# A change to a kernel

A Trainium2 kernel in raw Bass for eight cores. Each change is traced through the code before it is run; then its result is given, and at the end why.

## The inputs

From the reference program:

~~~python
kernel_name = 'mk_seq_postln_d1_jaxref_1024_720e92'
def setup_inputs(seed: int = 0):
    np.random.seed(seed)
    _w = jnp.asarray
    def _L0_attn_setup():
        import jax, jax.numpy as jnp
        import numpy as np
        EPS_LAM = 1e-08
        LN_EPS = 1e-05
        def _linear_recurrence(lam, values):
            B, T, D = values.shape
            a = jnp.broadcast_to(lam[None, None, :], (B, T, D))
            def combine(e1, e2):
                a1, b1 = e1
                a2, b2 = e2
                return (a1 * a2, a2 * b1 + b2)
            _, h = jax.lax.associative_scan(combine, (a, values), axis=1)
            return h
        key = jax.random.key(seed)
        ks = jax.random.split(key, 8)
        B, T, D = (8, 8192, 1024)
        x = jax.random.normal(ks[0], (B, T, D), dtype=jnp.float32)
        log_lambda_raw = jax.random.normal(ks[1], (D,), dtype=jnp.float32) * 0.5 - 1.0
        Wb = jax.random.normal(ks[2], (D, D), dtype=jnp.float32) / np.sqrt(D)
        bb = jnp.zeros((D,), dtype=jnp.float32)
        Wc = jax.random.normal(ks[3], (D, D), dtype=jnp.float32) / np.sqrt(D)
        bc = jnp.zeros((D,), dtype=jnp.float32)
        gamma = jnp.ones((D,), dtype=jnp.float32)
        beta = jnp.zeros((D,), dtype=jnp.float32)
        return {'x': x, 'log_lambda_raw': log_lambda_raw, 'Wb': Wb, 'bb': bb, 'Wc': Wc, 'bc': bc, 'gamma': gamma, 'beta': beta}
    _L0_attn_in = _L0_attn_setup()
    def _L0_ffn_setup():
        import jax, jax.numpy as jnp
        import numpy as np
        INT8_MAX = 127.0
        def _absmax_scale(x, axes):
            amax = jnp.max(jnp.abs(x), axis=axes, keepdims=True)
            return jnp.maximum(amax, 1e-12) / INT8_MAX
        key = jax.random.key(seed)
        k1, k2 = jax.random.split(key)
        lhs = jax.random.normal(k1, (4, 8192, 1024), dtype=jnp.float32)
        rhs = jax.random.normal(k2, (1024, 1024), dtype=jnp.float32)
        return {'lhs': lhs, 'rhs': rhs}
    _L0_ffn_in = _L0_ffn_setup()
    _d = {
        "L0_attn_x": _L0_attn_in["x"],
        "L0_attn_log_lambda_raw": _L0_attn_in["log_lambda_raw"],
        "L0_attn_Wb": _L0_attn_in["Wb"],
        "L0_attn_bb": _L0_attn_in["bb"],
        "L0_attn_Wc": _L0_attn_in["Wc"],
        "L0_attn_bc": _L0_attn_in["bc"],
        "L0_attn_gamma": _L0_attn_in["gamma"],
        "L0_attn_beta": _L0_attn_in["beta"],
        "L0_ffn_rhs": _L0_ffn_in["rhs"],
    }
    _x0 = _d["L0_attn_x"]
    _d["L0_attn_x"] = jax.random.normal(jax.random.fold_in(jax.random.key(seed), 1), (8, 8192, 1024), dtype=_x0.dtype)
    del _x0
    return _d
~~~

## The kernel

This version passes the check below.

~~~python
import contextlib
import numpy as np
import concourse.bass as bass
import concourse.mybir as mybir
from concourse.bass_utils import run_bass_kernel_spmd
F32 = mybir.dt.float32
BF16 = mybir.dt.bfloat16
AF = mybir.ActivationFunctionType
OP = mybir.AluOpType
AX = mybir.AxisListType
C23 = 12582912.0
C52 = 6755399441055744.0
LN_EPS = 1e-5
D = 1024
NDT = D // 128
CT = 256
def build_nc(T=8192):
    NT = T // 128
    NCH = T // CT
    NH = 2 * NCH
    nc = bass.Bass("TRN2", target_bir_lowering=False)
    xd = nc.dram_tensor("x", [T, D], F32, kind="ExternalInput")
    xTd = nc.dram_tensor("xT", [NH, 128, 4 * CT], F32, kind="ExternalInput")
    wbTd = nc.dram_tensor("wbT", [4, 128, NDT * 256], F32, kind="ExternalInput")
    wcTd = nc.dram_tensor("wcT", [D, D], F32, kind="ExternalInput")
    rhsTd = nc.dram_tensor("rhsT", [D, D], F32, kind="ExternalInput")
    lrd = nc.dram_tensor("lraw", [128, NDT], F32, kind="ExternalInput")
    bbd = nc.dram_tensor("bb", [128, NDT], F32, kind="ExternalInput")
    bcd = nc.dram_tensor("bc", [D], F32, kind="ExternalInput")
    gad = nc.dram_tensor("gamma", [D], F32, kind="ExternalInput")
    bed = nc.dram_tensor("beta", [D], F32, kind="ExternalInput")
    yd = nc.dram_tensor("y", [T, D], F32, kind="ExternalOutput")
    with contextlib.ExitStack() as stk:
        E = stk.enter_context
        def sbt(name, shape, dt=F32):
            return E(nc.sbuf_tensor(name, shape, dt))
        def sems(names):
            return [E(nc.semaphore(n)) for n in names.split()]
        wbh = sbt("wbh", [128, NDT * D], BF16)
        wbl = sbt("wbl", [128, NDT * D], BF16)
        wsh = sbt("wsh", [128, 7 * 4 * 512], BF16)
        wsl = sbt("wsl", [128, 7 * 4 * 512], BF16)
        qrs = sbt("qrs", [128, NDT * D], BF16)
        gam = sbt("gam", [128, D])
        bet = sbt("bet", [128, D])
        bcr = sbt("bcr", [128, D])
        csr = sbt("csr", [128, D])
        XT = [sbt(f"XT{i}", [128, 4 * CT]) for i in range(2)]
        xh = sbt("xh", [128, NDT * CT], BF16)
        xl = sbt("xl", [128, NDT * CT], BF16)
        gS = sbt("gS", [128, NDT * CT])
        car = sbt("car", [128, NDT])
        Sb = [sbt(f"Sb{i}", [128, 512]) for i in range(2)]
        ah = sbt("ah", [128, 7 * 512], BF16)
        al = sbt("al", [128, 7 * 512], BF16)
        pool = sbt("pool", [128, 8 * D])
        qb = [sbt(f"qb{i}", [128, D], BF16) for i in range(2)]
        qT = [sbt(f"qT{i}", [128, D], BF16) for i in range(2)]
        junk = sbt("junk", [128, D], BF16)
        idf = sbt("idf", [128, 128])
        small = sbt("small", [128, 64])
        stats = [sbt(f"stats{p}", [128, 32]) for p in range(4)]
        def pl(i, n=1):
            return pool[:, i * D:(i + n) * D]
        X = [pl(0), pl(1)]
        Z = [pl(2), pl(3), pl(4), pl(5)]
        Tb, Aq = pl(6), pl(7)
        def xrow(i):
            return X[i % 2] if i < NT - 2 else XT[i % 2][:]
        ST = [pl(2 * n, 2) for n in range(4)]
        RS = [csr[:], Z[2], Z[3], Tb, Aq, csr[:], Z[2], Z[3]]
        WT = [qrs[:].bitcast(F32)[:, i * 2048:(i + 1) * 2048] for i in range(2)]
        G = gS[:].rearrange("p (k t) -> p k t", k=NDT)
        def gq(tile, half):
            return G[:, half * 4:half * 4 + 4, tile * 128:tile * 128 + 128]
        def blocks(t):
            return t.rearrange("p (k t) -> p k t", k=4)
        def piece(w, r):
            return blocks(w[:, r * 512:(r + 1) * 512])
        PSRC = [gq(0, 0), blocks(Sb[0][:]), gq(0, 1), blocks(Sb[1][:]), gq(0, 1), gq(1, 0), gq(1, 1)]
        WP = [2, 4, 0, 5, 1, 3, 6]
        def wcomb(w, m, k):
            return w[:, (m * 4 + k) * 512:(m * 4 + k + 1) * 512]
        def wcombs(w, m0, m1, k):
            return w[:].rearrange("p (m k f) -> p m k f", m=7, k=4)[:, m0:m1, k, :]
        def col(o, w=1):
            return small[:, o:o + w]
        lamc, omc, bbc, nbb, csc, ics = (col(8 * j, 8) for j in range(6))
        wS, wN, cxc, i127, eps, chi, clo, ncx = (col(48 + j) for j in range(8))
        u12 = col(56, 4)
        SCI = {nm: j for j, nm in enumerate(
            ("szn0", "szn1", "mu1", "be1", "sq1", "va1", "rs1", "sr1", "mu2", "be2", "sq2", "va2", "rs2",
             "nm2", "am", "sro", "ivs", "sr2", "mu3", "be3", "sq3", "va3", "rs3", "nm3"))}
        def sc(i, nm):
            o = SCI[nm]
            return stats[i % 4][:, o:o + 1]
        ps1 = [E(nc.psum_tensor(f"psa{i}", [128, 512], F32)) for i in range(3)]
        ps2 = [E(nc.psum_tensor(f"psb{i}", [128, 512], F32)) for i in range(3)]
        ps3 = [E(nc.psum_tensor(f"psc{i}", [128, 512], F32)) for i in range(2)]
        ld_lam, ld_bb, ld_g, ld_be, ld_bc = sems("ld_lam ld_bb ld_g ld_be ld_bc")
        ld_wb = sems("ld_wb0 ld_wb1 ld_wb2 ld_wb3 ld_wb4")
        ld_wc = sems("ld_wc0 ld_wc1 ld_wc2 ld_wc3")
        ld_r = sems("ld_r0 ld_r1 ld_r2 ld_r3 ld_r4 ld_r5 ld_r6 ld_r7")
        ld_xT = sems("ld_xT0 ld_xT1")
        ld_x = sems("ld_x0 ld_x1")
        st_y = sems("st_y0 st_y1 st_y2 st_y3")
        g_iota, v_id, v_set, a_lam, v_om, a_wh, v_wl = sems("g_iota v_id v_set a_lam v_om a_wh v_wl")
        a_sc, v_T, a_cr, a_cs, v_cr, v_cs2 = sems("a_sc v_T a_cr a_cs v_cr v_cs2")
        v_bb, p_bc, v_bc = sems("v_bb p_bc v_bc")
        v_mx, v_cs, a_rA, v_rc, a_rq, p_cs, a_csr = sems("v_mx v_cs a_rA v_rc a_rq p_cs a_csr")
        ld_rT = sems("ld_rT0 ld_rT1")
        a_xh, g_xl, p_m1, v_scan, v_car, v_S, a_ph, g_pl = sems("a_xh g_xl p_m1 v_scan v_car v_S a_ph g_pl")
        g_xc, g_xb, p_m2, v_z, v_s1, v_t, a_s1, v_r1 = sems("g_xc g_xb p_m2 v_z v_s1 v_t a_s1 v_r1")
        v_s2, a_s2, a_nm2, a_n2, v_am, a_A, v_q = sems("v_s2 a_s2 a_nm2 a_n2 v_am a_A v_q")
        ld_qT = sems("ld_qT0 ld_qT1")
        p_m3, v_t3, v_r2, v_s3, a_s3, a_nm3, a_y = sems("p_m3 v_t3 v_r2 v_s3 a_s3 a_nm3 a_y")
        def quarter(w, n, k0=0, k1=NDT):
            return w[:].rearrange("p (k f) -> p k f", k=NDT)[:, k0:k1, n * 256:(n + 1) * 256]
        def stq(n, k0=0, k1=NDT):
            return ST[n].rearrange("p (k f) -> p k f", k=NDT)[:, k0:k1, :]
        with nc.Block() as blk:
            @blk.sync
            def _(e):
                def load_xT(m):
                    if m >= 2:
                        e.wait_ge(a_xh, m - 1)
                        e.wait_ge(g_xl, m - 1)
                    e.dma_start(XT[m % 2][:], xTd.ap()[m]).then_inc(ld_xT[m % 2], 16)
                def load_x(i):
                    if i >= NT - 2:
                        e.wait_ge(a_xh, i + 1)
                        e.wait_ge(g_xl, i + 1)
                    elif i >= 2:
                        e.wait_ge(v_r1, i - 1)
                    else:
                        wc_gone(0)
                    e.dma_start(xrow(i), bass.AP(xd, i * 128 * D, [[D, 128], [1, D]])).then_inc(ld_x[i % 2], 16)
                def load_wc(n):
                    e.wait_ge(v_wl, n + 1)
                    e.dma_start(ST[n].rearrange("p (k f) -> p k f", k=2),
                                bass.AP(wcTd, n * 128 * D, [[D, 128], [512 * D, 2], [1, D]])).then_inc(ld_wc[n], 16)
                def wc_gone(n):
                    e.wait_ge(a_cr, 2 * n + 2)
                    e.wait_ge(v_T, 4 * n + 4)
                    e.wait_ge(v_cr, 2 * n + 2)
                def load_r(j):
                    if 1 <= j < 5:
                        wc_gone(2 + (j - 1) // 2)
                    elif j >= 5:
                        e.wait_ge(a_rq, j - 4)
                    e.dma_start(RS[j], bass.AP(rhsTd, j * 128 * D, [[D, 128], [1, D]])).then_inc(ld_r[j], 16)
                def turn_r(j):
                    if j == 0:
                        e.wait_ge(a_cs, 4)
                        e.wait_ge(v_cs2, 4)
                    e.wait_ge(a_rq, j + 1)
                    e.dma_start_transpose(qrs[:].rearrange("p (k f) -> p k f", k=NDT)[:, :, j * 128:(j + 1) * 128],
                                          qT[j % 2][:]).then_inc(ld_rT[j % 2], 16)
                def turn_q(i):
                    if i >= 2:
                        e.wait_ge(p_m3, 2 * (i - 2) + 2)
                    else:
                        e.wait_ge(ld_rT[i], 64)
                    e.wait_ge(v_q, i + 1)
                    e.dma_start_transpose(qT[i % 2][:].rearrange("p (k f) -> p k f", k=NDT),
                                          qb[i % 2][:]).then_inc(ld_qT[i % 2], 16)
                def store_y(i):
                    e.wait_ge(a_y, i + 1)
                    e.dma_start(bass.AP(yd, i * 128 * D, [[D, 128], [1, D]]), Z[i % 4]).then_inc(st_y[i % 4], 16)
                load_xT(0)
                e.dma_start(ST[0][:, 0:1024], wbTd.ap()[0, :, 0:1024]).then_inc(ld_wb[0], 16)
                e.dma_start(ST[0][:, 1024:2048], wbTd.ap()[0, :, 1024:2048]).then_inc(ld_wb[4], 16)
                load_xT(1)
                for n in range(1, 4):
                    e.dma_start(ST[n], wbTd.ap()[n]).then_inc(ld_wb[n], 16)
                load_xT(2)
                load_xT(3)
                for n in range(4):
                    load_wc(n)
                load_r(0)
                load_xT(4)
                load_xT(5)
                e.dma_start(bcr[:], bass.AP(bcd, 0, [[0, 128], [1, D]])).then_inc(ld_bc, 16)
                load_x(0)
                e.dma_start(bet[:], bass.AP(bed, 0, [[0, 128], [1, D]])).then_inc(ld_be, 16)
                load_x(1)
                load_r(1)
                load_r(2)
                load_r(3)
                load_r(4)
                e.dma_start(gam[:], bass.AP(gad, 0, [[0, 128], [1, D]])).then_inc(ld_g, 16)
                for j in range(3):
                    turn_r(j)
                    load_r(5 + j)
                turn_r(3)
                turn_r(4)
                for c in range(NCH - 1):
                    if c > 1:
                        store_y(2 * c - 2)
                    load_x(2 * c + 2)
                    if c == 0:
                        turn_r(5)
                    if c + 3 < NCH:
                        load_xT(2 * c + 6)
                    if c == 0:
                        turn_r(6)
                    if c + 3 < NCH:
                        load_xT(2 * c + 7)
                    if c == 0:
                        turn_r(7)
                    if c == 1:
                        store_y(0)
                    turn_q(2 * c)
                    if c:
                        store_y(2 * c - 1)
                    load_x(2 * c + 3)
                    turn_q(2 * c + 1)
                turn_q(NT - 2)
                store_y(NT - 4)
                turn_q(NT - 1)
                for i in range(NT - 3, NT):
                    store_y(i)
                for r in range(4):
                    e.wait_ge(st_y[r], 16 * (NT // 4))
            @blk.gpsimd
            def _(e):
                e.iota(idf[:], [[1, 128]], channel_multiplier=0,
                       allow_small_or_imprecise_dtypes=True).then_inc(g_iota, 1)
                e.iota(junk[:, 0:128], [[0, 128]], channel_multiplier=1,
                       allow_small_or_imprecise_dtypes=True).then_inc(g_iota, 1)
                def x_lo(m):
                    c, h = m // 2, m % 2
                    e.wait_ge(a_xh, m + 1)
                    if c >= 2:
                        e.wait_ge(p_m1, 4 * c)
                    hi, lo = (ah, al) if c == 0 else (xh, xl)
                    e.tensor_tensor(lo[:, h * 1024:(h + 1) * 1024], XT[m % 2][:],
                                    hi[:, h * 1024:(h + 1) * 1024], OP.subtract).then_inc(g_xl, 1)
                def g_lo(c, r):
                    e.wait_ge(a_ph, 7 * c + r + 1)
                    e.tensor_tensor(piece(al, r), PSRC[r], piece(ah, r), OP.subtract).then_inc(g_pl, 1)
                def x_bc(i):
                    e.wait_ge(ld_x[i % 2], 16 * (i // 2 + 1))
                    if i < 2:
                        e.wait_ge(a_cr, 4)
                        e.wait_ge(v_T, 8)
                        e.wait_ge(v_cr, 4)
                        e.wait_ge(v_bc, 2)
                    elif i < 4:
                        e.wait_ge(a_rq, i + 5)
                    if i >= 4:
                        e.wait_ge(st_y[i % 4], 16 * (i // 4))
                    e.tensor_tensor(Z[i % 4], xrow(i), bcr[:], OP.add).then_inc(g_xc, 1)
                def x_beta(i):
                    e.wait_ge(g_xc, i + 1)
                    if i == 0:
                        e.wait_ge(ld_be, 16)
                    e.tensor_tensor(xrow(i), xrow(i), bet[:], OP.add).then_inc(g_xb, 1)
                for m in range(4):
                    x_lo(m)
                for r in range(7):
                    g_lo(0, r)
                x_bc(0)
                x_bc(1)
                x_beta(0)
                x_beta(1)
                for c in range(NCH - 1):
                    for r in range(3):
                        g_lo(c + 1, r)
                    if c + 2 < NCH:
                        x_lo(2 * c + 4)
                    g_lo(c + 1, 3)
                    g_lo(c + 1, 4)
                    if c + 2 < NCH:
                        x_lo(2 * c + 5)
                    g_lo(c + 1, 5)
                    g_lo(c + 1, 6)
                    for i in (2 * c + 2, 2 * c + 3):
                        x_bc(i)
                        x_beta(i)
            @blk.tensor
            def _(e):
                def mm1(c, g):
                    n = 4 * c + g
                    b = n % 3
                    hi, lo = (ah, al) if c == 0 else (xh, xl)
                    if g == 0:
                        e.wait_ge(a_xh, 2 * c + 1)
                    if n >= 3:
                        e.wait_ge(v_scan, 2 * (n - 3) + 2)
                    idx = 0
                    for t, (wt, xt) in enumerate(((wbh, hi), (wbl, hi), (wbh, lo))):
                        if t == 1 and c == 0:
                            e.wait_ge(v_wl, g + 1)
                        if t == 2 and g == 0:
                            e.wait_ge(g_xl, 2 * c + 2)
                        for kk in range(NDT):
                            if t == 0 and kk % 4 == 0 and c == 0:
                                e.wait_ge(a_wh, 1 + kk // 4 if g == 0 else g + 2)
                            if t == 0 and kk == 4 and g == 0:
                                e.wait_ge(a_xh, 2 * c + 2)
                            for jo in range(2):
                                j = 2 * g + jo
                                ins = e.matmul(ps1[b][:, jo * CT:(jo + 1) * CT],
                                               wt[:, kk * D + j * 128: kk * D + (j + 1) * 128],
                                               xt[:, kk * CT:(kk + 1) * CT],
                                               start=(idx == 0), stop=(idx == 47))
                                idx += 1
                    ins.then_inc(p_m1, 1)
                def bias_row(h):
                    idx = 0
                    for u, m, us in (((qT[0], 2, 2), (qT[1], 0, 4)), ((qT[0], 3, 2), (junk, 1, 6)))[h]:
                        e.wait_ge(v_bb, us)
                        for t, (uo, wt) in enumerate(((0, wsh), (512, wsh), (0, wsl))):
                            for kk in range(4):
                                if m == 2 and t == 0:
                                    e.wait_ge(a_cr, 2 * kk + 2)
                                if m == 2 and t == 2:
                                    e.wait_ge(v_cr, 2 * kk + 1)
                                if m == 0 and t == 2:
                                    e.wait_ge(v_cr, 2 * kk + 2)
                                if m == 3 and t == 0:
                                    e.wait_ge(a_cs, kk + 1)
                                if m == 3 and t == 2:
                                    e.wait_ge(v_cs2, kk + 1)
                                ins = e.matmul(ps3[h][:], u[:, uo + kk * 128:uo + (kk + 1) * 128],
                                               wcomb(wt, m, kk), start=(idx == 0), stop=(idx == 23))
                                idx += 1
                    ins.then_inc(p_bc, 1)
                def scale_row():
                    e.wait_ge(v_cs, 16)
                    e.wait_ge(v_bc, 2)
                    e.wait_ge(v_id, 1)
                    for j in range(NDT):
                        ins = e.transpose(ps3[j // 4][:, (j % 4) * 128:(j % 4 + 1) * 128],
                                          csc[:, j:j + 1].broadcast_to([128, 128]), idf[:])
                    ins.then_inc(p_cs, 1)
                def prod(c, r):
                    bank = ps2[(0, 1, 2, 0, 1, 0, 2)[r]]
                    if c or r >= 3:
                        e.wait_ge(v_z, 8 * c + (-1, -3, 0, 1, 2, 4, 3)[r])
                    e.wait_ge(a_ph, 7 * c + r + 1)
                    idx = 0
                    for t, (gt, wt) in enumerate(((ah, wsh), (ah, wsl), (al, wsh))):
                        if t == 2:
                            e.wait_ge(g_pl, 7 * c + r + 1)
                        for kk in range(4):
                            ins = e.matmul(bank[:], gt[:, r * 512 + kk * 128:r * 512 + (kk + 1) * 128],
                                           wcomb(wt, WP[r], kk),
                                           start=(idx == 0 and r in (0, 1, 2, 6)),
                                           stop=(idx == 11), skip_group_check=True)
                            idx += 1
                    ins.then_inc(p_m2, 1)
                def mm3(i, h, ps=ps3):
                    if i == 0:
                        e.wait_ge(a_csr, h + 1)
                        e.wait_ge(ld_rT[0], 64)
                        e.wait_ge(ld_rT[1], 64)
                    elif i == NT - 2:
                        e.wait_ge(v_scan, 8 * NCH)
                    elif i == NT - 1:
                        e.wait_ge(v_t3, 2 * (i - 2) + h + 1)
                    else:
                        e.wait_ge(v_t3, 2 * (i - 1) + h + 1)
                    e.wait_ge(ld_qT[i % 2], 16 * (i // 2 + 1))
                    for kk in range(NDT):
                        ins = e.matmul(ps[h][:], qT[i % 2][:, kk * 128:(kk + 1) * 128],
                                       qrs[:, kk * D + h * 512: kk * D + (h + 1) * 512],
                                       start=(kk == 0), stop=(kk == NDT - 1))
                    ins.then_inc(p_m3, 1)
                for g in range(4):
                    mm1(0, g)
                for g in range(3):
                    mm1(1, g)
                bias_row(0)
                for c in range(NCH - 1):
                    mm1(c + 1, 3)
                    for r in range(3):
                        prod(c, r)
                        if c == 0 and r == 0:
                            bias_row(1)
                    if c == 1:
                        mm3(0, 0)
                        mm3(0, 1)
                    prod(c, 3)
                    prod(c, 4)
                    if c:
                        mm3(2 * c - 1, 0)
                        mm3(2 * c - 1, 1)
                    prod(c, 5)
                    prod(c, 6)
                    if c + 2 < NCH:
                        mm1(c + 2, 0)
                        mm1(c + 2, 1)
                        if c == 0:
                            scale_row()
                        mm1(c + 2, 2)
                        if c:
                            mm3(2 * c, 0)
                            mm3(2 * c, 1)
                for r in range(5):
                    prod(NCH - 1, r)
                mm3(NT - 4, 0)
                mm3(NT - 4, 1)
                prod(NCH - 1, 5)
                prod(NCH - 1, 6)
                mm3(NT - 3, 0)
                mm3(NT - 3, 1)
                mm3(NT - 2, 0, ps1)
                mm3(NT - 2, 1, ps1)
                mm3(NT - 1, 0)
                mm3(NT - 1, 1)
            @blk.vector
            def _(e):
                def w_lo(n):
                    e.wait_ge(a_wh, n + 2)
                    e.tensor_tensor(quarter(wbl, n), stq(n), quarter(wbh, n), OP.subtract).then_inc(v_wl, 1)
                def wc_sums(n):
                    b, t, om = ST[n], WT[n % 2], omc[:, n:n + 1]
                    e.wait_ge(a_sc, n + 1)
                    if n >= 2:
                        e.wait_ge(a_cs, n - 1)
                        e.wait_ge(v_cs2, n - 1)
                    e.scalar_tensor_tensor(t[:, 0:512], b[:, 512:1024], om, b[:, 1536:2048],
                                           OP.mult, OP.subtract).then_inc(v_T, 1)
                    e.wait_ge(v_T, 4 * n + 1)
                    e.scalar_tensor_tensor(t[:, 1024:1536], b[:, 0:512], om, t[:, 0:512],
                                           OP.mult, OP.subtract).then_inc(v_T, 1)
                    e.wait_ge(v_T, 4 * n + 2)
                    e.tensor_tensor(t[:, 512:1024], b[:, 1536:2048], t[:, 1024:1536], OP.subtract).then_inc(v_T, 1)
                    e.tensor_tensor(t[:, 1536:2048], b[:, 1024:1536], t[:, 1024:1536], OP.subtract).then_inc(v_T, 1)
                def wc_lo_raw(n):
                    e.wait_ge(a_cr, 2 * n + 2)
                    e.scalar_tensor_tensor(wcomb(wsl, 2, n), ST[n][:, 0:512], omc[:, n:n + 1], wcomb(wsh, 2, n),
                                           OP.mult, OP.subtract).then_inc(v_cr, 1)
                    e.tensor_tensor(wcombs(wsl, 0, 2, n), ST[n][:, D:2 * D].rearrange("p (m f) -> p m f", m=2),
                                    wcombs(wsh, 0, 2, n), OP.subtract).then_inc(v_cr, 1)
                def wc_lo_sum(n):
                    e.wait_ge(a_cs, n + 1)
                    e.wait_ge(v_T, 4 * n + 4)
                    e.tensor_tensor(wcombs(wsl, 3, 7, n), WT[n % 2].rearrange("p (m f) -> p m f", m=4),
                                    wcombs(wsh, 3, 7, n), OP.subtract).then_inc(v_cs2, 1)
                def bc_add(h):
                    e.wait_ge(p_bc, h + 1)
                    if h == 0:
                        e.wait_ge(ld_bc, 16)
                    e.tensor_tensor(bcr[:, h * 512:(h + 1) * 512], ps3[h][:],
                                    bcr[:, h * 512:(h + 1) * 512], OP.add).then_inc(v_bc, 1)
                def rhs_max(j):
                    e.wait_ge(ld_r[j], 16)
                    e.tensor_reduce(csc[:, j:j + 1], RS[j], AX.X, OP.max,
                                    apply_absolute_value=True).then_inc(v_mx, 1)
                    e.wait_ge(v_mx, j + 1)
                    e.tensor_scalar(csc[:, j:j + 1], csc[:, j:j + 1], 1e-12, i127, OP.max, OP.mult).then_inc(v_cs, 1)
                    e.wait_ge(v_cs, 2 * j + 1)
                    e.reciprocal(ics[:, j:j + 1], csc[:, j:j + 1]).then_inc(v_cs, 1)
                def rhs_clip(j):
                    e.wait_ge(a_rA, j + 1)
                    e.tensor_scalar(RS[j], RS[j], chi, clo, OP.min, OP.max).then_inc(v_rc, 1)
                def scan(n):
                    c, g = n // 4, n % 4
                    e.wait_ge(p_m1, n + 1)
                    if c:
                        e.wait_ge(a_ph, 7 * c - 1 + g // 2)
                        e.wait_ge(g_pl, 7 * c - 1 + g // 2)
                        e.wait_ge(v_car, c)
                    for jo in range(2):
                        j = 2 * g + jo
                        e.tensor_tensor_scan(gS[:, j * CT:(j + 1) * CT],
                                             lamc[:, j:j + 1].broadcast_to([128, CT]),
                                             ps1[n % 3][:, jo * CT:(jo + 1) * CT],
                                             car[:, j:j + 1] if c else nbb[:, j:j + 1],
                                             OP.mult, OP.add).then_inc(v_scan, 1)
                def carry(c):
                    e.wait_ge(v_scan, 8 * c + 8)
                    e.tensor_copy(car[:].unsqueeze(2), G[:, :, CT - 1:CT]).then_inc(v_car, 1)
                def sum1(c):
                    e.wait_ge(v_scan, 8 * c + 8)
                    e.tensor_tensor(blocks(Sb[0][:]), gq(1, 0), gq(1, 1), OP.add).then_inc(v_S, 1)
                def sum2(c):
                    e.wait_ge(v_S, 4 * c + 1)
                    e.tensor_tensor(blocks(Sb[1][:]), blocks(Sb[0][:]), gq(0, 0), OP.subtract).then_inc(v_S, 1)
                    e.wait_ge(v_car, c + 1)
                    e.tensor_tensor(gq(1, 0), gq(1, 0), gq(0, 0), OP.subtract).then_inc(v_S, 1)
                def sum4(c):
                    e.wait_ge(v_S, 4 * c + 2)
                    e.wait_ge(a_ph, 7 * c + 3)
                    e.wait_ge(g_pl, 7 * c + 3)
                    e.tensor_tensor(gq(0, 1), gq(0, 1), blocks(Sb[1][:]), OP.subtract).then_inc(v_S, 1)
                def evac(c, n):
                    r, bank, tile, half = ((0, 0, 0, 0), (1, 1, 1, 1), (2, 2, 0, 0), (3, 0, 0, 1), (4, 1, 0, 1),
                                           (5, 0, 1, 0), (5, 0, 1, 1), (6, 2, 1, 0))[n]
                    i = 2 * c + tile
                    e.wait_ge(p_m2, 7 * c + r + 1)
                    zh = Z[i % 4][:, half * 512:(half + 1) * 512]
                    if n in (0, 1, 3, 5):
                        e.wait_ge(g_xc, i + 1)
                        e.tensor_tensor(zh, ps2[bank][:], zh, OP.add).then_inc(v_z, 1)
                    else:
                        e.wait_ge(v_z, 8 * c + (0, 0, 1, 0, 4, 0, 2, 6)[n])
                        e.scalar_tensor_tensor(zh, ps2[bank][:], 1.0, zh, OP.mult, OP.add,
                                               accum_out=sc(i, f"szn{half}")).then_inc(v_z, 1)
                def mean_bias(mu, be, vsem, n):
                    e.wait_ge(vsem, n)
                    e.scalar_tensor_tensor(be, mu, mu, eps, OP.mult, OP.subtract, reverse1=True).then_inc(vsem, 1)
                def norm1_t(i):
                    if i == 0:
                        e.wait_ge(a_rq, 4)
                    e.wait_ge(v_z, 8 * (i // 2) + (8 if i % 2 else 5))
                    e.tensor_scalar(sc(i, "mu1"), sc(i, "szn0"), sc(i, "szn1"), -1.0 / D,
                                    OP.add, OP.mult).then_inc(v_s1, 1)
                    mean_bias(sc(i, "mu1"), sc(i, "be1"), v_s1, 2 * i + 1)
                    if i == 0:
                        e.wait_ge(ld_g, 16)
                    e.scalar_tensor_tensor(Tb, Z[i % 4], sc(i, "mu1"), gam[:], OP.add, OP.mult).then_inc(v_t, 1)
                def norm1_r(i):
                    e.wait_ge(v_t, i + 1)
                    e.wait_ge(a_s1, 3 * i + 3)
                    e.wait_ge(g_xb, i + 1)
                    e.scalar_tensor_tensor(Z[i % 4], Tb, sc(i, "rs1"), xrow(i), OP.mult, OP.add,
                                           accum_out=sc(i, "sr1")).then_inc(v_r1, 1)
                    e.wait_ge(v_r1, i + 1)
                    e.tensor_scalar(sc(i, "mu2"), sc(i, "sr1"), -1.0 / D, None, OP.mult).then_inc(v_s2, 1)
                    mean_bias(sc(i, "mu2"), sc(i, "be2"), v_s2, 2 * i + 1)
                def absmax(i):
                    e.wait_ge(a_n2, i + 1)
                    e.tensor_reduce(sc(i, "am"), Z[i % 4], AX.X, OP.max, apply_absolute_value=True).then_inc(v_am, 1)
                    e.wait_ge(v_am, 3 * i + 1)
                    e.tensor_scalar(sc(i, "sro"), sc(i, "am"), 1e-12, i127, OP.max, OP.mult).then_inc(v_am, 1)
                    e.wait_ge(v_am, 3 * i + 2)
                    e.reciprocal(sc(i, "ivs"), sc(i, "sro")).then_inc(v_am, 1)
                def q_round(i):
                    e.wait_ge(a_A, i + 1)
                    if i >= 2:
                        e.wait_ge(ld_qT[i % 2], 16 * (i // 2))
                    e.tensor_scalar(qb[i % 2][:], Aq, cxc, None, OP.subtract).then_inc(v_q, 1)
                def mm3_evac(i, ps=ps3):
                    for h in range(2):
                        e.wait_ge(p_m3, 2 * i + h + 1)
                        if h == 0:
                            e.wait_ge(v_am, 3 * i + 2)
                            e.wait_ge(a_csr, 2)
                        e.scalar_tensor_tensor(Tb[:, h * 512:(h + 1) * 512], ps[h][:], sc(i, "sro"),
                                               csr[:, h * 512:(h + 1) * 512], OP.mult, OP.mult).then_inc(v_t3, 1)
                    e.wait_ge(v_t3, 2 * i + 2)
                    e.wait_ge(a_A, i + 1)
                    e.scalar_tensor_tensor(Z[i % 4], Tb, 1.0, Z[i % 4], OP.mult, OP.add,
                                           accum_out=sc(i, "sr2")).then_inc(v_r2, 1)
                    e.wait_ge(v_r2, i + 1)
                    e.tensor_scalar(sc(i, "mu3"), sc(i, "sr2"), -1.0 / D, None, OP.mult).then_inc(v_s3, 1)
                    mean_bias(sc(i, "mu3"), sc(i, "be3"), v_s3, 2 * i + 1)
                e.memset(wS, 1.0).then_inc(v_set, 1)
                e.memset(i127, 127.0).then_inc(v_set, 1)
                e.memset(eps, LN_EPS).then_inc(v_set, 1)
                e.wait_ge(v_set, 3)
                e.reciprocal(i127, i127).then_inc(v_set, 1)
                e.tensor_scalar(wS, wS, C52, C52, OP.add, OP.subtract).then_inc(v_set, 1)
                e.wait_ge(v_set, 5)
                e.tensor_scalar(wN, wS, -1.0, 1.0, OP.mult, OP.add).then_inc(v_set, 1)
                e.tensor_scalar(cxc, wS, C52, C23, OP.mult, OP.bypass).then_inc(v_set, 1)
                e.wait_ge(v_set, 7)
                e.scalar_tensor_tensor(cxc, wN, C23, cxc, OP.mult, OP.add).then_inc(v_set, 1)
                e.wait_ge(v_set, 8)
                e.tensor_scalar(chi, cxc, 127.0, None, OP.add).then_inc(v_set, 1)
                e.tensor_scalar(clo, cxc, -127.0, None, OP.add).then_inc(v_set, 1)
                e.tensor_scalar(ncx, cxc, -1.0, None, OP.mult).then_inc(v_set, 1)
                e.wait_ge(g_iota, 2)
                e.tensor_tensor(idf[:], idf[:], junk[:, 0:128], OP.is_equal).then_inc(v_id, 1)
                w_lo(0)
                e.wait_ge(a_lam, 1)
                e.tensor_scalar(omc, lamc, -1.0, 1.0, OP.mult, OP.add).then_inc(v_om, 1)
                w_lo(1)
                e.wait_ge(v_om, 1)
                e.tensor_scalar(ics, omc, 1e-30, None, OP.max).then_inc(v_om, 1)
                e.wait_ge(v_om, 2)
                e.reciprocal(ics, ics).then_inc(v_om, 1)
                e.wait_ge(v_om, 3)
                e.wait_ge(ld_bb, 16)
                e.tensor_tensor(bbc, bbc, ics, OP.mult).then_inc(v_om, 1)
                e.wait_ge(v_om, 4)
                e.tensor_scalar(nbb, bbc, -1.0, None, OP.mult).then_inc(v_om, 1)
                e.wait_ge(v_om, 5)
                e.tensor_tensor(u12, bbc[:, 0:4], bbc[:, 4:8], OP.add).then_inc(v_om, 1)
                w_lo(2)
                e.wait_ge(v_om, 6)
                e.wait_ge(v_id, 1)
                e.wait_ge(v_set, 11)
                scan(0)
                w_lo(3)
                scan(1)
                wc_sums(0)
                scan(2)
                scan(3)
                carry(0)
                sum1(0)
                sum2(0)
                for n, (u, dst) in enumerate(((bbc[:, 0:4], qT[0]), (bbc[:, 4:8], qT[1]), (u12, junk))):
                    ub = u.unsqueeze(2).broadcast_to([128, 4, 128])
                    e.tensor_copy(blocks(dst[:, 0:512]), ub).then_inc(v_bb, 1)
                    e.wait_ge(v_bb, 2 * n + 1)
                    e.tensor_tensor(blocks(dst[:, 512:1024]), ub, blocks(dst[:, 0:512]), OP.subtract).then_inc(v_bb, 1)
                wc_lo_raw(0)
                wc_sums(1)
                sum4(0)
                wc_lo_raw(1)
                wc_lo_sum(0)
                scan(4)
                wc_sums(2)
                wc_lo_raw(2)
                wc_lo_sum(1)
                wc_sums(3)
                wc_lo_raw(3)
                scan(5)
                wc_lo_sum(2)
                wc_lo_sum(3)
                rhs_max(0)
                bc_add(0)
                scan(6)
                bc_add(1)
                rhs_max(1)
                scan(7)
                carry(1)
                sum1(1)
                rhs_clip(0)
                evac(0, 0)
                sum2(1)
                rhs_max(2)
                evac(0, 1)
                rhs_clip(1)
                rhs_max(3)
                evac(0, 2)
                rhs_clip(2)
                rhs_max(4)
                evac(0, 3)
                rhs_clip(3)
                sum4(1)
                evac(0, 4)
                norm1_t(0)
                rhs_clip(4)
                norm1_r(0)
                rhs_max(5)
                evac(0, 5)
                evac(0, 6)
                rhs_max(6)
                rhs_clip(5)
                absmax(0)
                evac(0, 7)
                rhs_max(7)
                rhs_clip(6)
                norm1_t(1)
                rhs_clip(7)
                q_round(0)
                norm1_r(1)
                scan(8)
                absmax(1)
                scan(9)
                q_round(1)
                scan(10)
                for c in range(1, NCH - 1):
                    a, b = 2 * c, 2 * c + 1
                    scan(4 * c + 7)
                    carry(c + 1)
                    sum1(c + 1)
                    evac(c, 0)
                    sum2(c + 1)
                    evac(c, 1)
                    evac(c, 2)
                    if c == 1:
                        mm3_evac(0)
                    evac(c, 3)
                    sum4(c + 1)
                    evac(c, 4)
                    norm1_t(a)
                    norm1_r(a)
                    mm3_evac(a - 1)
                    evac(c, 5)
                    evac(c, 6)
                    absmax(a)
                    evac(c, 7)
                    if c + 2 == NCH:
                        break
                    norm1_t(b)
                    q_round(a)
                    norm1_r(b)
                    scan(4 * c + 8)
                    absmax(b)
                    scan(4 * c + 9)
                    q_round(b)
                    scan(4 * c + 10)
                    mm3_evac(a)
                evac(NCH - 1, 0)
                norm1_t(NT - 3)
                q_round(NT - 4)
                evac(NCH - 1, 1)
                norm1_r(NT - 3)
                evac(NCH - 1, 2)
                evac(NCH - 1, 3)
                absmax(NT - 3)
                evac(NCH - 1, 4)
                norm1_t(NT - 2)
                q_round(NT - 3)
                norm1_r(NT - 2)
                mm3_evac(NT - 4)
                evac(NCH - 1, 5)
                evac(NCH - 1, 6)
                evac(NCH - 1, 7)
                absmax(NT - 2)
                norm1_t(NT - 1)
                q_round(NT - 2)
                norm1_r(NT - 1)
                mm3_evac(NT - 3)
                absmax(NT - 1)
                q_round(NT - 1)
                mm3_evac(NT - 2, ps1)
                mm3_evac(NT - 1)
            @blk.scalar
            def _(e):
                def x_hi(m):
                    c, h = m // 2, m % 2
                    e.wait_ge(ld_xT[m % 2], 16 * (m // 2 + 1))
                    if c >= 2:
                        e.wait_ge(p_m1, 4 * c)
                    hi = ah if c == 0 else xh
                    e.copy(hi[:, h * 1024:(h + 1) * 1024], XT[m % 2][:]).then_inc(a_xh, 1)
                def w_hi(n):
                    if n == 0:
                        for k0 in (0, 4):
                            e.wait_ge(ld_wb[k0], 16)
                            e.copy(quarter(wbh, 0, k0, k0 + 4), stq(0, k0, k0 + 4)).then_inc(a_wh, 1)
                    else:
                        e.wait_ge(ld_wb[n], 16)
                        e.copy(quarter(wbh, n), stq(n)).then_inc(a_wh, 1)
                def wc_scale(n):
                    e.wait_ge(ld_wc[n], 16)
                    if n == 0:
                        e.wait_ge(v_om, 1)
                    e.activation(ST[n][:, D:2 * D], ST[n][:, D:2 * D], AF.Copy,
                                 scale=omc[:, n + 4:n + 5]).then_inc(a_sc, 1)
                def wc_hi_raw(n):
                    e.wait_ge(a_sc, n + 1)
                    e.copy(wcombs(wsh, 0, 2, n), ST[n][:, D:2 * D].rearrange("p (m f) -> p m f", m=2)).then_inc(a_cr, 1)
                    e.activation(wcomb(wsh, 2, n), ST[n][:, 0:512], AF.Copy, scale=omc[:, n:n + 1]).then_inc(a_cr, 1)
                def wc_hi_sum(n):
                    e.wait_ge(v_T, 4 * n + 4)
                    e.copy(wcombs(wsh, 3, 7, n), WT[n % 2].rearrange("p (m f) -> p m f", m=4)).then_inc(a_cs, 1)
                def g_hi(c, r):
                    if c:
                        e.wait_ge(p_m2, 7 * (c - 1) + r + 1)
                    elif r == 0:
                        e.wait_ge(p_m1, 4)
                    if r == 0:
                        e.wait_ge(v_scan, 8 * c + 4)
                    elif r in (2, 6):
                        e.wait_ge(v_scan, 8 * c + 8)
                    else:
                        e.wait_ge(v_S, 4 * c + {1: 1, 3: 2, 5: 3, 4: 4}[r])
                    e.copy(piece(ah, r), PSRC[r]).then_inc(a_ph, 1)
                def rhs_A(j):
                    e.wait_ge(v_cs, 2 * j + 2)
                    e.activation(RS[j], RS[j], AF.Identity, bias=cxc, scale=ics[:, j:j + 1]).then_inc(a_rA, 1)
                def rhs_q(j):
                    e.wait_ge(v_rc, j + 1)
                    if j < 2:
                        e.wait_ge(p_bc, 2)
                    else:
                        e.wait_ge(ld_rT[j % 2], 16 * (j // 2))
                    e.activation(qT[j % 2][:], RS[j], AF.Identity, bias=ncx, scale=1.0).then_inc(a_rq, 1)
                def rstd(i, t, vsem, asem):
                    sq, be, va, rs = (sc(i, x + t) for x in ("sq", "be", "va", "rs"))
                    e.wait_ge(asem, 3 * i + 1)
                    e.wait_ge(vsem, 2 * i + 2)
                    e.activation(va, sq, AF.Ln, bias=be, scale=1.0 / D).then_inc(asem, 1)
                    e.wait_ge(asem, 3 * i + 2)
                    e.activation(rs, va, AF.Exp, bias=0.0, scale=-0.5).then_inc(asem, 1)
                def norm1(i):
                    e.wait_ge(v_z, 8 * (i // 2) + (8 if i % 2 else 5))
                    e.activation(junk[:], Z[i % 4], AF.Square, accum_out=sc(i, "sq1")).then_inc(a_s1, 1)
                    rstd(i, "1", v_s1, a_s1)
                def norm2(i):
                    e.wait_ge(v_r1, i + 1)
                    e.activation(junk[:], Z[i % 4], AF.Square, accum_out=sc(i, "sq2")).then_inc(a_s2, 1)
                    rstd(i, "2", v_s2, a_s2)
                    e.wait_ge(a_s2, 3 * i + 3)
                    e.activation(sc(i, "nm2"), sc(i, "mu2"), AF.Copy, scale=sc(i, "rs2")).then_inc(a_nm2, 1)
                    e.wait_ge(a_nm2, i + 1)
                    e.activation(Z[i % 4], Z[i % 4], AF.Identity, bias=sc(i, "nm2"),
                                 scale=sc(i, "rs2")).then_inc(a_n2, 1)
                def scale_q(i):
                    e.wait_ge(a_n2, i + 1)
                    e.wait_ge(v_am, 3 * i + 3)
                    if i:
                        e.wait_ge(v_q, i)
                    else:
                        e.wait_ge(a_rq, 5)
                    e.activation(Aq, Z[i % 4], AF.Identity, bias=cxc, scale=sc(i, "ivs")).then_inc(a_A, 1)
                def norm3(i):
                    e.wait_ge(v_r2, i + 1)
                    e.activation(junk[:], Z[i % 4], AF.Square, accum_out=sc(i, "sq3")).then_inc(a_s3, 1)
                    rstd(i, "3", v_s3, a_s3)
                    e.wait_ge(a_s3, 3 * i + 3)
                    e.activation(sc(i, "nm3"), sc(i, "mu3"), AF.Copy, scale=sc(i, "rs3")).then_inc(a_nm3, 1)
                    e.wait_ge(a_nm3, i + 1)
                    e.activation(Z[i % 4], Z[i % 4], AF.Identity, bias=sc(i, "nm3"),
                                 scale=sc(i, "rs3")).then_inc(a_y, 1)
                e.dma_start(lamc, lrd.ap()).then_inc(ld_lam, 16)
                e.dma_start(bbc, bbd.ap()).then_inc(ld_bb, 16)
                x_hi(0)
                e.wait_ge(ld_lam, 16)
                e.activation(lamc, lamc, AF.Sigmoid).then_inc(a_lam, 1)
                w_hi(0)
                x_hi(1)
                w_hi(1)
                w_hi(2)
                x_hi(2)
                w_hi(3)
                x_hi(3)
                wc_scale(0)
                wc_hi_raw(0)
                wc_scale(1)
                wc_hi_sum(0)
                wc_hi_raw(1)
                for r in range(4):
                    g_hi(0, r)
                wc_scale(2)
                wc_hi_raw(2)
                wc_hi_sum(1)
                for r in range(4, 7):
                    g_hi(0, r)
                wc_scale(3)
                wc_hi_raw(3)
                wc_hi_sum(2)
                wc_hi_sum(3)
                rhs_A(0)
                rhs_A(1)
                x_hi(4)
                x_hi(5)
                g_hi(1, 0)
                rhs_q(0)
                g_hi(1, 1)
                rhs_A(2)
                rhs_q(1)
                g_hi(1, 2)
                rhs_A(3)
                rhs_q(2)
                g_hi(1, 3)
                rhs_A(4)
                rhs_q(3)
                norm1(0)
                g_hi(1, 4)
                rhs_q(4)
                norm2(0)
                rhs_A(5)
                g_hi(1, 5)
                rhs_A(6)
                rhs_q(5)
                scale_q(0)
                g_hi(1, 6)
                rhs_A(7)
                rhs_q(6)
                norm1(1)
                rhs_q(7)
                norm2(1)
                scale_q(1)
                e.wait_ge(p_cs, 1)
                e.wait_ge(a_rq, 6)
                for h in range(2):
                    e.copy(csr[:, h * 512:(h + 1) * 512], ps3[h][:]).then_inc(a_csr, 1)
                for c in range(1, NCH - 1):
                    a, b = 2 * c, 2 * c + 1
                    if c > 1:
                        norm3(a - 2)
                    if c + 2 < NCH:
                        x_hi(2 * c + 4)
                        x_hi(2 * c + 5)
                    for r in range(4):
                        g_hi(c + 1, r)
                    norm1(a)
                    if c == 1:
                        norm3(0)
                    g_hi(c + 1, 4)
                    norm2(a)
                    g_hi(c + 1, 5)
                    scale_q(a)
                    g_hi(c + 1, 6)
                    norm1(b)
                    norm3(a - 1)
                    norm2(b)
                    scale_q(b)
                norm1(NT - 2)
                norm2(NT - 2)
                norm3(NT - 4)
                scale_q(NT - 2)
                norm1(NT - 1)
                norm2(NT - 1)
                norm3(NT - 3)
                scale_q(NT - 1)
                norm3(NT - 2)
                norm3(NT - 1)
    return nc
def kernel(L0_attn_x, L0_attn_log_lambda_raw, L0_attn_Wb, L0_attn_bb,
           L0_attn_Wc, L0_attn_bc, L0_attn_gamma, L0_attn_beta, L0_ffn_rhs):
    B, T, _ = L0_attn_x.shape
    nc = build_nc(T=T)
    nc.finalize()
    def quarters(w):
        return np.ascontiguousarray(np.asarray(w).T.reshape(NDT, 128, 4, 256).transpose(2, 1, 0, 3)).reshape(4, 128, -1)
    def halves(x):
        x = x.reshape(T // CT, CT, 2, 4, 128).transpose(0, 2, 4, 3, 1)
        return np.ascontiguousarray(x).reshape(T // CT * 2, 128, 4 * CT)
    base = {
        "wbT": quarters(L0_attn_Wb),
        "wcT": np.ascontiguousarray(np.asarray(L0_attn_Wc).T),
        "rhsT": np.ascontiguousarray(np.asarray(L0_ffn_rhs).T),
        "lraw": np.ascontiguousarray(np.asarray(L0_attn_log_lambda_raw).reshape(NDT, 128).T),
        "bb": np.ascontiguousarray(np.asarray(L0_attn_bb).reshape(NDT, 128).T),
        "bc": np.ascontiguousarray(np.asarray(L0_attn_bc)),
        "gamma": np.ascontiguousarray(np.asarray(L0_attn_gamma)),
        "beta": np.ascontiguousarray(np.asarray(L0_attn_beta)),
    }
    x = np.asarray(L0_attn_x)
    in_maps = [dict(base, x=np.ascontiguousarray(x[b]), xT=halves(x[b]))
               for b in range(B)]
    res = run_bass_kernel_spmd(nc, in_maps, core_ids=list(range(B)))
    return np.stack([np.asarray(res.results[b]["y"]) for b in range(B)], axis=0)
~~~

## The check

Each version is built for the chip and then run in the instruction-level simulator with its race detector on. The run must end, and the outputs must be finite and agree with the reference within bounds. A version can fail by a data race, a semaphore race, a deadlock, NaN or inf, wrong values, a read of memory that it has not written, or a refusal by the build. The simulator fills memory that was never written with NaN and refuses most reads of bytes that still belong to an earlier tile.

## Change 1, to the kernel above

~~~diff
--- before.py
+++ after.py
@@ -130,6 +130,7 @@
                     if i >= NT - 2:
                         e.wait_ge(a_xh, i + 1)
                         e.wait_ge(g_xl, i + 1)
+                        e.wait_ge(g_xc, i - 1)
                     elif i >= 2:
                         e.wait_ge(v_r1, i - 1)
                     else:
@@ -195,8 +196,6 @@
                 turn_r(3)
                 turn_r(4)
                 for c in range(NCH - 1):
-                    if c > 1:
-                        store_y(2 * c - 2)
                     load_x(2 * c + 2)
                     if c == 0:
                         turn_r(5)
@@ -208,8 +207,8 @@
                         load_xT(2 * c + 7)
                     if c == 0:
                         turn_r(7)
-                    if c == 1:
-                        store_y(0)
+                    if c:
+                        store_y(2 * c - 2)
                     turn_q(2 * c)
                     if c:
                         store_y(2 * c - 1)
@@ -379,9 +378,9 @@
                         prod(c, r)
                         if c == 0 and r == 0:
                             bias_row(1)
-                    if c == 1:
-                        mm3(0, 0)
-                        mm3(0, 1)
+                    if c:
+                        mm3(2 * c - 2, 0)
+                        mm3(2 * c - 2, 1)
                     prod(c, 3)
                     prod(c, 4)
                     if c:
@@ -395,9 +394,6 @@
                         if c == 0:
                             scale_row()
                         mm1(c + 2, 2)
-                        if c:
-                            mm3(2 * c, 0)
-                            mm3(2 * c, 1)
                 for r in range(5):
                     prod(NCH - 1, r)
                 mm3(NT - 4, 0)
@@ -665,8 +661,7 @@
                     sum2(c + 1)
                     evac(c, 1)
                     evac(c, 2)
-                    if c == 1:
-                        mm3_evac(0)
+                    mm3_evac(a - 2)
                     evac(c, 3)
                     sum4(c + 1)
                     evac(c, 4)
@@ -687,7 +682,6 @@
                     scan(4 * c + 9)
                     q_round(b)
                     scan(4 * c + 10)
-                    mm3_evac(a)
                 evac(NCH - 1, 0)
                 norm1_t(NT - 3)
                 q_round(NT - 4)
@@ -867,16 +861,13 @@
                     e.copy(csr[:, h * 512:(h + 1) * 512], ps3[h][:]).then_inc(a_csr, 1)
                 for c in range(1, NCH - 1):
                     a, b = 2 * c, 2 * c + 1
-                    if c > 1:
-                        norm3(a - 2)
                     if c + 2 < NCH:
                         x_hi(2 * c + 4)
                         x_hi(2 * c + 5)
                     for r in range(4):
                         g_hi(c + 1, r)
                     norm1(a)
-                    if c == 1:
-                        norm3(0)
+                    norm3(a - 2)
                     g_hi(c + 1, 4)
                     norm2(a)
                     g_hi(c + 1, 5)
~~~

### Trace

1. Hunks in order, with T=8192, so NT=64 and NCH=32.
 - `load_x`: for i=62, 63 adds `e.wait_ge(g_xc, i - 1)` on the sync queue.
 - sync loop: `store_y(2 * c - 2)` moves from ahead of `load_x(2 * c + 2)` to just ahead of `turn_q(2 * c)`, now for every c≥1. Touches Z slots, `a_y`, `st_y`.
 - tensor: `mm3(2 * c - 2, h)` after prod(c,2) for every c≥1; the `mm3(2 * c, h)` at the trip's end goes. Touches ps3, qT, `p_m3`, `v_t3`, `ld_qT`.
 - vector: `mm3_evac(a - 2)` after evac(c,2) for every c; the trailing `mm3_evac(a)` goes. Touches Tb, Z, stats.
 - scalar: `norm3(a - 2)` after `norm1(a)` for every c; the leading copy goes. Touches junk, stats, Z, `a_y`.

2. Is every index issued once and in order? Tensor: c=1 gives mm3(0), mm3(1); c=2 gives 2, 3; c=30 gives 58, 59; the tail gives 60 to 63. Vector: trip c gives 2c-2 then 2c-1, ending at 58, 59 on c=30, where the `break` comes after evac(30,7), so both are already issued; the tail gives 60 to 63. Scalar: norm3 runs 0,1 up to 58,59, then 60 to 63. Stores: 0 up to 59, then 60, then 61 to 63. No index is lost or doubled, so waits such as `p_m3 >= 2*i+h+1`, `a_s3 >= 3*i+1` and `a_y >= i+1` keep their meaning.

3. mm3(2c-2,h) waits `v_t3 >= 2*(2c-3)+h+1`, which is mm3_evac(2c-3), issued in vector trip c-1. mm3(2c-1,h) waits for mm3_evac(2c-2), which sits after evac(c,2), and evac(c,2) needs prod(c,2), ahead of mm3 in the tensor queue. For c=1, mm3(0) still waits `a_csr`, whose copies have read ps3. Each bank is therefore written only after its reader's increment. At the end, mm3(60) waits for mm3_evac(59), which is in vector trip 30.

4. Can tensor and vector block each other at c=10? mm3(18) needs turn_q(18), in sync trip 9, which needs q_round(18), vector trip 9. Vector trip 10 begins with scan(47), fed by mm1(11,3) at the head of tensor trip 10; evac(10,0..2) are fed by prod(10,0..2); mm3_evac(18) is fed by mm3(18). Then evac(10,3) needs prod(10,3), right after it on the tensor queue. sum4(11) needs `a_ph >= 80` and `g_pl >= 80`, that is g_hi(11,2) and g_lo(11,2); the scalar queue has g_hi(11,0..3) before norm1(20). Nothing ahead of them needs a later vector instruction.

5. Scalar order at c=10: g_hi(11,0..3), norm1(20), norm3(18), g_hi(11,4). norm1(20) waits `v_z >= 85`, evac(10,4), and then `v_s1`, from norm1_t(20); both lie after mm3_evac(18) and sum4(11) and need no scalar work beyond g_hi(11,2). norm3(18) waits `v_r2 >= 19`, already earlier in the vector queue. norm1_r(20) needs `a_s1 >= 63`, given before norm3(18). There is no cycle.

6. Does moving the store back close a loop through sync? At c=10 the queue is load_x(22), load_xT(26), load_xT(27), store_y(18), turn_q(20), store_y(19), load_x(23), turn_q(21).
 - load_x(22) waits `v_r1 >= 21`, norm1_r(20).
 - load_xT(26), (27) wait for x_lo(24), x_lo(25), which are in gpsimd trip 10, before x_bc(22). x_lo(25) stands behind g_lo(11,4), hence g_hi(11,4), hence sum4(11) and prod(10,4), none needing store_y(18).
 - x_bc(22) waits `st_y[2] >= 80`, five stores to Z[2] (2, 6, 10, 14, 18), thus store_y(18). Its first consumer, evac(11,0), lies after q_round(20) and norm1_r(21) in the vector queue, so turn_q(20) and load_x(23) are not held by it.
 - store_y(19) needs norm3(19), after norm1(21) in scalar trip 10; norm1(21) waits evac(10,7), which needs x_bc(21) from gpsimd trip 9. The chain runs only backward.

7. First and last trips. c=1: store_y(0) was already in this place, and mm3(0), mm3_evac(0), norm3(0) too. c=30: load_x(62) newly waits `g_xc >= 61`, x_bc(60). That needs load_x(60) and store_y(56) (`st_y[0] >= 240`, fifteen stores), both in sync trip 29. load_x(63) waits x_bc(61), needing load_x(61) and store_y(57), also trip 29. x_bc(62) needs store_y(58), which stands before turn_q(60); q_round(60) comes after evac(31,0), which needs x_bc(62). Here the store's place matters: it is ahead of turn_q(60), so q_round(60) is reachable. x_bc(63) needs load_x(63) after turn_q(60); its first consumer evac(31,1) follows q_round(60). This drains.

8. Semaphore mixing on `ld_x[0]`: could load 62's increments satisfy x_bc(60)'s wait at 496? With the store moved, load_x(62) might issue earlier; the new wait puts it after x_bc(60) has finished. For ordinary i, `v_r1 >= i-1` follows norm1_r(i-2), which follows `g_xb` and so x_bc(i-2). The Trainium skill's DMA page warns that two DMAs in flight on one semaphore can fill each other's count; these waits exclude it. `ld_qT` is guarded by `p_m3 >= 2*(i-2)+2`, and `st_y[r]` by x_bc standing between successive stores to the slot.

9. Tb and Z. mm3_evac(18) writes Tb; its previous reader norm1_r(19) was followed by `e.wait_ge(v_r1, i + 1)` on vector. Its own last read is followed by `e.wait_ge(v_r2, i + 1)` before norm1_t(20) rewrites Tb. The inner read of Tb waits `v_t3 >= 2*i+2`. Z[18%4] is updated after `a_A >= 19`, scale_q(18)'s read, and overwritten by x_bc(22) only after its store. What about XT[0] as xrow(62)? `a_xh >= 63` and `g_xl >= 63` cover both earlier readers.

10. Stats and junk. Slot 18%4 is also tile 22's. Tile 22 writes szn, mu1 and so on in trip 11, while norm3(18) uses sq3, mu3, be3, va3, rs3, nm3; tile 22's such fields wait until trip 12, after x_bc(22), which follows store_y(18). `sro` of 18 is read by mm3_evac(18) in trip 10; tile 22's `sro` comes in trip 11 after `v_r2` was awaited. For junk, norm1(20)'s Square is awaited through `a_s1 >= 61` in `rstd` before norm3(18)'s Square writes it, and that one through `a_s3 >= 55` before norm2(20).

11. qT and qb. turn_q(20) overwrites qT[0] after `p_m3 >= 38`, mm3(18,1), now in tensor trip 10 before prod(10,3). q_round(20) waits `ld_qT[0] >= 160`, turn_q(18). Both lie behind, and all DMA transposes stay on the sync queue, one descriptor stream.

12. Weighing. The operands are unchanged and the arithmetic per tile is the same, so values should hold. The riskiest places are the late store_y(58) feeding x_bc(62), closed by its position ahead of `turn_q(2 * c)`, and load_x(62) against `ld_x[0]`, closed by `e.wait_ge(g_xc, i - 1)`. No fault was met; the forecast is a pass.

Verdict before the run: it passes the check (chance of passing: 93 in 100).

### Result

The version passed the check. It also gave the right result on a Trainium2 chip.

## Why change 1 passed

A near version failed with a semaphore race:

~~~text
SemaphoreRace: SP (I-717) increments semaphore 124:ld_x0 from 496 to 512 and is not ordered after Pool (I-1682)'s wait for it >= 496, which can be met by SP (I-702) (incremented it to 496) and also by this update: on hardware the wait may pass after either.
~~~

From that version to this one:

~~~diff
--- before.py
+++ after.py
@@ -131,4 +131,5 @@
                         e.wait_ge(a_xh, i + 1)
                         e.wait_ge(g_xl, i + 1)
+                        e.wait_ge(g_xc, i - 1)
                     elif i >= 2:
                         e.wait_ge(v_r1, i - 1)
~~~

It holds because `load_x(62)` cannot issue until `x_bc(60)` has finished. Both even loads count on `ld_x[0]`: load 60 raises it from 480 to 496 and load 62 to 512. `x_bc(60)` waits for `16 * (i // 2 + 1)`, which is 496.

For ordinary tiles, `e.wait_ge(v_r1, i - 1)` follows `norm1_r(i - 2)` and its `g_xb` wait, so the earlier Pool wait has passed. Tiles 62 and 63 skip that branch. Their `a_xh` wait is met by `x_hi` on the scalar queue, and their `g_xl` wait by `x_lo`, which precedes `x_bc(60)` on the Pool queue, so neither says anything about `x_bc(60)`.

In the near version, SP I-717 took the semaphore to 512 unordered with Pool I-1682's wait for 496, which I-702 should meet; by these counts they are load 62, `x_bc(60)` and load 60. The added `e.wait_ge(g_xc, i - 1)` asks for 61, the increment of `x_bc(60)`; for load 63 it asks for 62.

In the kernel before the change, `store_y(58)` and its `a_y` wait for 59 stood ahead of `load_x(62)`. That it is what protected the pair is not shown: the chain back through `norm3(58)`, `mm3_evac(58)` and `scan(126)` reaches `g_lo(30, 6)`, which stands just ahead of `x_bc(60)` on the Pool queue, and not `x_bc(60)` itself.

The rule comes from the message: a wait must not be open to a later, unordered increment. The DMA skill page agrees that DMAs in flight sharing a semaphore can fill each other's count.

The trace in hindsight. The forecast was right. Step 8 decided it: it asked whether load 62's increments could meet the wait at 496 and closed that with the new `g_xc` wait, which step 7 correctly counted as 61. Step 7's store chain also recounts: fifteen stores for 240, and `store_y(58)` ahead of `turn_q(60)`, with `q_round(60)` after `evac(31,0)`.

The pass settles in the checker the doubts about ps3, Tb, stats slots and queue cycles, and the run gave the right result on the chip too. No step rested on left-out lines.

To carry over. When a store or other waiting instruction is moved from ahead of a DMA load, check that each load's increment on a shared semaphore stays ordered after the previous consumer's wait, or after the increments which that wait counts, above all for the last tiles that take a different guard branch.
